# First-batch input products alternating between the two PSUM tensors, with the matching PE waits, DVE rotation operands and weight-mean bank

A Trainium2 kernel in raw Bass, reviewed for correctness before it was run.

## The reference

~~~python
import numpy as np
import jax
import jax.numpy as jnp
def _softmax(x, axis=-1):
    return jax.nn.softmax(x, axis=axis)
def _gelu(x):
    return jax.nn.gelu(x, approximate=True)
def _silu(x):
    return jax.nn.silu(x)
def _sigmoid(x):
    return jax.nn.sigmoid(x)
def _layernorm(x, axis=-1, eps=1e-05):
    m = jnp.mean(x, axis=axis, keepdims=True)
    v = jnp.var(x, axis=axis, keepdims=True)
    return (x - m) / jnp.sqrt(v + eps)
def _scatter_add(tgt, idx, src, axis=0):
    return tgt.at[idx].add(src)
def _segment_sum(src, seg, n):
    return jax.ops.segment_sum(src, seg, n)
kernel_name = 'mk_seq_postln_d1_jaxref_r2_a62a91'
def setup_inputs(seed: int=0):
    np.random.seed(seed)
    _w = jnp.asarray
    def _L0_attn_setup():
        import jax, jax.numpy as jnp
        import numpy as np
        B, L, H, P = (4, 2048, 512, 128)
        def _bin_op(ei, ej):
            A_i, Bu_i = ei
            A_j, Bu_j = ej
            return (A_j * A_i, A_j * Bu_i + Bu_j)
        def _s5(x, log_real, imag, B_real, B_imag, C_real, C_imag, D, log_Delta):
            Lam = jax.lax.complex(-jnp.exp(log_real), imag)
            B_tilde = jax.lax.complex(B_real, B_imag)
            C_tilde = jax.lax.complex(C_real, C_imag)
            Delta = jnp.exp(log_Delta)
            Lambda_bar = jnp.exp(Lam * Delta)
            Lam_safe = jnp.where(jnp.abs(Lam) < 1e-06, jnp.full_like(Lam, 1e-06), Lam)
            B_bar = ((Lambda_bar - 1.0) / Lam_safe)[:, None] * B_tilde
            Bu = x.astype(jnp.complex64) @ B_bar.T
            La = jnp.broadcast_to(Lambda_bar[None, None, :], Bu.shape)
            _, xs = jax.lax.associative_scan(_bin_op, (La, Bu), axis=1)
            ys = jnp.real(xs @ C_tilde.T) + D * x
            return jax.nn.gelu(ys, approximate=False)
        key = jax.random.key(seed)
        ks = jax.random.split(key, 17)
        std_b = 1.0 / H ** 0.5
        std_c = 1.0 / P ** 0.5
        d = {'x': jax.random.normal(ks[0], (B, L, H), dtype=jnp.float32)}
        for i, pfx in enumerate(['fwd', 'bwd']):
            o = 1 + 8 * i
            d[pfx + '_log_real'] = jax.random.normal(ks[o], (P,)) * 0.5
            d[pfx + '_imag'] = jax.random.normal(ks[o + 1], (P,))
            d[pfx + '_B_real'] = jax.random.normal(ks[o + 2], (P, H)) * std_b
            d[pfx + '_B_imag'] = jax.random.normal(ks[o + 3], (P, H)) * std_b
            d[pfx + '_C_real'] = jax.random.normal(ks[o + 4], (H, P)) * std_c
            d[pfx + '_C_imag'] = jax.random.normal(ks[o + 5], (H, P)) * std_c
            d[pfx + '_D'] = jnp.ones((H,), dtype=jnp.float32)
            d[pfx + '_log_Delta'] = jnp.zeros((P,), dtype=jnp.float32)
        return d
    _L0_attn_in = _L0_attn_setup()
    def _L0_ffn_setup():
        import jax, jax.numpy as jnp
        import numpy as np
        EPS = 1e-05
        @jax.custom_vjp
        def ste_quantize(w):
            scale = jnp.maximum(jnp.mean(jnp.abs(w)), EPS)
            return jnp.clip(jnp.round(w / scale), -1.0, 1.0)
        def _ste_fwd(w):
            return (ste_quantize(w), None)
        def _ste_bwd(_, g):
            return (g,)
        ste_quantize.defvjp(_ste_fwd, _ste_bwd)
        key = jax.random.key(seed)
        k1, k2 = jax.random.split(key)
        x = jax.random.normal(k1, (8, 4096, 512), dtype=jnp.float32)
        weight = jax.random.normal(k2, (512, 512), dtype=jnp.float32) * 0.02
        return {'x': x, 'weight': weight}
    _L0_ffn_in = _L0_ffn_setup()
    _d = {'L0_attn_x': _L0_attn_in['x'], 'L0_attn_fwd_log_real': _L0_attn_in['fwd_log_real'], 'L0_attn_fwd_imag': _L0_attn_in['fwd_imag'], 'L0_attn_fwd_B_real': _L0_attn_in['fwd_B_real'], 'L0_attn_fwd_B_imag': _L0_attn_in['fwd_B_imag'], 'L0_attn_fwd_C_real': _L0_attn_in['fwd_C_real'], 'L0_attn_fwd_C_imag': _L0_attn_in['fwd_C_imag'], 'L0_attn_fwd_D': _L0_attn_in['fwd_D'], 'L0_attn_fwd_log_Delta': _L0_attn_in['fwd_log_Delta'], 'L0_attn_bwd_log_real': _L0_attn_in['bwd_log_real'], 'L0_attn_bwd_imag': _L0_attn_in['bwd_imag'], 'L0_attn_bwd_B_real': _L0_attn_in['bwd_B_real'], 'L0_attn_bwd_B_imag': _L0_attn_in['bwd_B_imag'], 'L0_attn_bwd_C_real': _L0_attn_in['bwd_C_real'], 'L0_attn_bwd_C_imag': _L0_attn_in['bwd_C_imag'], 'L0_attn_bwd_D': _L0_attn_in['bwd_D'], 'L0_attn_bwd_log_Delta': _L0_attn_in['bwd_log_Delta'], 'L0_ffn_weight': _L0_ffn_in['weight']}
    _x0 = _d['L0_attn_x']
    _d['L0_attn_x'] = jax.random.normal(jax.random.fold_in(jax.random.key(seed), 1), (4, 2048, 512), dtype=_x0.dtype)
    del _x0
    return _d
def reference(L0_attn_x, L0_attn_fwd_log_real, L0_attn_fwd_imag, L0_attn_fwd_B_real, L0_attn_fwd_B_imag, L0_attn_fwd_C_real, L0_attn_fwd_C_imag, L0_attn_fwd_D, L0_attn_fwd_log_Delta, L0_attn_bwd_log_real, L0_attn_bwd_imag, L0_attn_bwd_B_real, L0_attn_bwd_B_imag, L0_attn_bwd_C_real, L0_attn_bwd_C_imag, L0_attn_bwd_D, L0_attn_bwd_log_Delta, L0_ffn_weight):
    def _L0_attn_ref(x, fwd_log_real, fwd_imag, fwd_B_real, fwd_B_imag, fwd_C_real, fwd_C_imag, fwd_D, fwd_log_Delta, bwd_log_real, bwd_imag, bwd_B_real, bwd_B_imag, bwd_C_real, bwd_C_imag, bwd_D, bwd_log_Delta):
        import jax, jax.numpy as jnp
        import numpy as np
        B, L, H, P = (4, 2048, 512, 128)
        def _bin_op(ei, ej):
            A_i, Bu_i = ei
            A_j, Bu_j = ej
            return (A_j * A_i, A_j * Bu_i + Bu_j)
        def _s5(x, log_real, imag, B_real, B_imag, C_real, C_imag, D, log_Delta):
            Lam = jax.lax.complex(-jnp.exp(log_real), imag)
            B_tilde = jax.lax.complex(B_real, B_imag)
            C_tilde = jax.lax.complex(C_real, C_imag)
            Delta = jnp.exp(log_Delta)
            Lambda_bar = jnp.exp(Lam * Delta)
            Lam_safe = jnp.where(jnp.abs(Lam) < 1e-06, jnp.full_like(Lam, 1e-06), Lam)
            B_bar = ((Lambda_bar - 1.0) / Lam_safe)[:, None] * B_tilde
            Bu = x.astype(jnp.complex64) @ B_bar.T
            La = jnp.broadcast_to(Lambda_bar[None, None, :], Bu.shape)
            _, xs = jax.lax.associative_scan(_bin_op, (La, Bu), axis=1)
            ys = jnp.real(xs @ C_tilde.T) + D * x
            return jax.nn.gelu(ys, approximate=False)
        y_f = _s5(x, fwd_log_real, fwd_imag, fwd_B_real, fwd_B_imag, fwd_C_real, fwd_C_imag, fwd_D, fwd_log_Delta)
        x_flip = jnp.flip(x, axis=1)
        y_b = _s5(x_flip, bwd_log_real, bwd_imag, bwd_B_real, bwd_B_imag, bwd_C_real, bwd_C_imag, bwd_D, bwd_log_Delta)
        return y_f + jnp.flip(y_b, axis=1)
    def _L0_ffn_ref(x, weight):
        import jax, jax.numpy as jnp
        import numpy as np
        EPS = 1e-05
        @jax.custom_vjp
        def ste_quantize(w):
            scale = jnp.maximum(jnp.mean(jnp.abs(w)), EPS)
            return jnp.clip(jnp.round(w / scale), -1.0, 1.0)
        def _ste_fwd(w):
            return (ste_quantize(w), None)
        def _ste_bwd(_, g):
            return (g,)
        ste_quantize.defvjp(_ste_fwd, _ste_bwd)
        w_ternary = ste_quantize(weight)
        scale = jnp.maximum(jnp.mean(jnp.abs(weight)), EPS)
        return jnp.einsum('bsi,oi->bso', x, w_ternary * scale)
    x = L0_attn_x
    x = _layernorm(x + _L0_attn_ref(x, L0_attn_fwd_log_real, L0_attn_fwd_imag, L0_attn_fwd_B_real, L0_attn_fwd_B_imag, L0_attn_fwd_C_real, L0_attn_fwd_C_imag, L0_attn_fwd_D, L0_attn_fwd_log_Delta, L0_attn_bwd_log_real, L0_attn_bwd_imag, L0_attn_bwd_B_real, L0_attn_bwd_B_imag, L0_attn_bwd_C_real, L0_attn_bwd_C_imag, L0_attn_bwd_D, L0_attn_bwd_log_Delta), axis=-1)
    x = _layernorm(x + _L0_ffn_ref(x, L0_ffn_weight), axis=-1)
    return x
_drawn_inputs = setup_inputs
def setup_inputs(seed=0):
    import zlib
    import numpy as np
    out = dict(_drawn_inputs(seed))
    spreads = {'L0_attn_fwd_D': (1.0, 0.2),
     'L0_attn_fwd_log_Delta': (0.0, 0.1),
     'L0_attn_bwd_D': (1.0, 0.2),
     'L0_attn_bwd_log_Delta': (0.0, 0.1)}
    factors = {}
    for name, (base, spread) in spreads.items():
        noise = np.random.default_rng([zlib.crc32(name.encode()), seed]).standard_normal(out[name].shape)
        drawn = base * np.exp(spread * noise) if base else spread * noise
        out[name] = jnp.asarray(drawn.astype(out[name].dtype))
    for name, factor in factors.items():
        out[name] = (out[name] * factor).astype(out[name].dtype)
    return out
~~~

## The kernel before

This version passed the check below.

Parts that the change does not touch are left out, as marked.

~~~python
import concourse.bass as bass
from concourse import mybir
from contextlib import ExitStack
import numpy as np
P = 128
NB, L, H = 4, 2048, 512
T = 512
NK = L // T
HB = H // P
TB = T // P
EPS = 1e-5
LAM_MIN = 1e-6
MAGIC = 12582912.0
TWO_PI = 2 * np.pi
PI_1 = float(np.float32(6.28125))
PI_2 = float(np.float32(TWO_PI - PI_1))
PI_3 = float(np.float32(TWO_PI - PI_1 - PI_2))
PI_DOWN = float(np.nextafter(np.float32(np.pi), np.float32(0)))
F_, B_ = 0, 1
def build(nc, x_d, bt_d, ct_d, wt_d, d_d, par_d, out_d):
    f32, f32r = mybir.dt.float32, mybir.dt.float32r
    ALU = mybir.AluOpType
    ACT = mybir.ActivationFunctionType
    ctx = ExitStack()
    with ctx:
        def sb(name, shape, dt=f32):
            return ctx.enter_context(nc.sbuf_tensor(name, [P] + shape, dt))
        def sem(name):
            return ctx.enter_context(nc.semaphore(name))
        x_a = sb("x_a", [HB, T])
        x_hi = sb("x_hi", [2, HB, T], f32r)
        x_lo = sb("x_lo", [2, HB, T], f32r)
        x_b = sb("x_b", [HB, T])
        bt_hi = sb("bt_hi", [HB, 4, P], f32r)
        bt_lo = sb("bt_lo", [HB, 4, P], f32r)
        ct = sb("ct", [4, H])
        wc = sb("wc", [HB, H], f32r)
        d_sb = sb("d_sb", [2, HB])
        tab_in = sb("tab_in", [2, 2, T])
        tab_out = sb("tab_out", [2, 2, T])
        v_f = sb("v_f", [NK, 2, T])
        st_b = sb("st_b", [NK, 2, T])
        z = sb("z", [2, T])
        st_f = sb("st_f", [2, T])
        prod = sb("prod", [2, 2, T])
        y = sb("y", [2 * HB, T])
        s = sb("s", [HB, T])
# ... lines 48 to 62 left out
        ident = sb("ident", [P])
        over_h = sb("over_h", [P])
        minus_half = sb("minus_half", [TB])
        rho = sb("rho", [2])
        scale = sb("scale", [1])
        pu = ctx.enter_context(nc.psum_tensor("pu", [P, 2, 2, T], f32))
        py = ctx.enter_context(nc.psum_tensor("py", [P, 4, T], f32))
# ... lines 70 to 78 left out
        phase_ready, sincos_ready = sem("phase_ready"), sem("sincos_ready")
        abs_sums, mean_abs, thresholds = sem("abs_sums"), sem("mean_abs"), sem("thresholds")
        ternary_ready, row_means, wc_ready = sem("ternary_ready"), sem("row_means"), sem("wc_ready")
        means_copied = sem("means_copied")
# ... lines 83 to 86 left out
        in_products = sem("in_products")
        zb_ready, outb_products = sem("zb_ready"), sem("outb_products")
        rotated = sem("rotated")
        xb_loaded = sem("xb_loaded")
        zf_ready, outf_products = sem("zf_ready"), sem("outf_products")
        y_done, y_read = sem("y_done"), sem("y_read")
        gelu_ready, s_added = sem("gelu_ready"), sem("s_added")
        s_hi_ready, s_lo_ready = sem("s_hi_ready"), sem("s_lo_ready")
        t_done, t_copied, t_squared = sem("t_done"), sem("t_copied"), sem("t_squared")
        ff_done, w_ready = sem("ff_done"), sem("w_ready")
        stats_ready = sem("stats_ready")
        halves_read, gap_squared, vars_ready = sem("halves_read"), sem("gap_squared"), sem("vars_ready")
        eps_added, var_ready = sem("eps_added"), sem("var_ready")
        rstd_ready, shift_ready = sem("rstd_ready"), sem("shift_ready")
        final_ready, stored = sem("final_ready"), sem("stored")
        def first(b):
            return isinstance(b, int) and b == 0
        def last(b):
            return isinstance(b, int) and b == NB
        def chunk_a(b, k):
            return NK * b + k
        def chunk_b(b, k):
            return NK * (b - 1) + k
        def ahead(b, k):
            return last(b) and 0 < k < NK
        def outputs(b, k):
            here = range(HB if ahead(b, k) else 0, 2 * HB)
            return here, range(HB if ahead(b, k + 1) else 0)
        def following(b, k):
            return (b, k + 1) if k < NK - 1 else (b + 1, 0)
        def slot(b, pos):
            return pos + (b % 2) * (NK - 1 - 2 * pos)
        def rotations(b, k):
            if first(b):
                return 3 * k - 1 if k else 0
            begun = 3 * NK + 1 + 4 * NK * (b - 1)
            if last(b):
                return begun + k
            return begun + (4 * k - 1 if k else 0)
        def forward_ready(b, k):
            if last(b) and k:
                return rotations(b, k)
            return rotations(b, k) - (1 if k == 1 else 2)
        def start(eng, *sems):
            for x in sems:
                eng.sem_inc(x, 16 if x is stored else 1)
        def steps(eng, step):
            for k in range(NK):
                step(0, k)
            with eng.Fori(1, NB) as b:
                for k in range(NK):
                    step(b, k)
            for k in range(NK):
                step(NB, k)
        bt_raw = s[:, :, :].rearrange("p h (c q) -> p h c q", c=4)
        wt_raw = y[:, 0:HB, :]
# ... lines 143 to 156 left out
        gain = sb("gain", [4])
        abs_sum, half_scale, minus_half_scale = (sb(x, [1]) for x in ("abs_sum", "half_scale", "minus_half_scale"))
        block = ctx.enter_context(nc.Block())
        @block.sync
        def _(sp):
            sp.dma_start(par[:, :], par_d).then_inc(par_loaded, 16)
            sp.dma_start(bt_raw, bt_d).then_inc(bt_loaded, 16)
            def load_a(b, k):
                if not (first(b) and k == 0):
                    sp.wait_ge(x_lo_ready, HB * chunk_a(b, k))
                sp.dma_start(x_a[:, :, :], x_d[bass.ds((NK * b) % (NK * NB) + (NK - 1 - k), 1)]
                             .rearrange("o p h t -> p (o h) t")).then_inc(xa_loaded, 16)
            load_a(0, 0)
            def step(b, k):
                if first(b) and k == 0:
                    sp.dma_start(wt_raw, wt_d).then_inc(wt_loaded, 16)
                    sp.dma_start(ct[:, :, :], ct_d).then_inc(out_weights_loaded, 16)
                    sp.dma_start(d_sb[:, :, :], d_d).then_inc(out_weights_loaded, 16)
                if not last(b):
                    load_a(*following(b, k))
                if first(b) and k == NK - 1:
                    sp.dma_start(x_b[:, :, :], x_d[0]).then_inc(xb_loaded, 16)
                if not first(b) and not (last(b) and k == NK - 1):
                    if last(b):
                        sp.wait_ge(y_read, 2 * HB * (chunk_b(b, k) + 1))
                    sp.wait_ge(s_added, 1 + 2 * HB * chunk_b(b, k) + (HB if last(b) else 2 * HB))
                    sp.dma_start(x_b[:, :, :], x_d[bass.ds(chunk_b(b, k) + 1, 1)]
                                 .rearrange("o p h t -> p (o h) t")).then_inc(xb_loaded, 16)
            steps(sp, step)
            sp.wait_ge(stored, 16 + 16 * (NB * NK + 1))
        @block.tensor
        def _(pe):
            start(pe, y_done, ff_done)
            def u_products(b, k, directions=(F_, B_)):
                for d in directions:
                    if first(b) and k and d == B_:
                        pe.wait_ge(outb_products, chunk_a(b, k))
                    elif not (first(b) and k == 0):
                        pe.wait_ge(rotated, rotations(b, k) + (-1 if d == F_ else k > 0))
                    if first(b) and k == 0 and d == F_:
                        pe.wait_ge(bt_hi_ready, 1)
                    for c in range(2):
                        for h in range(HB):
                            if d == 0 and c == 0:
                                pe.wait_ge(x_hi_ready, HB * chunk_a(b, k) + h + 1)
                            nc.tensor.matmul(pu[:, d, c, :], bt_hi[:, h, 2 * d + c, :], x_hi[:, k % 2, h, :],
                                             start=(h == 0), stop=False)
                    if first(b) and k == 0:
                        pe.wait_ge(bt_lo_ready, d + 1)
                    for c in range(2):
                        for h in range(HB):
                            nc.tensor.matmul(pu[:, d, c, :], bt_lo[:, h, 2 * d + c, :], x_hi[:, k % 2, h, :],
                                             start=False, stop=False)
                    for c in range(2):
                        for h in range(HB):
                            if d == 0 and c == 0:
                                pe.wait_ge(x_lo_ready, HB * chunk_a(b, k) + h + 1)
                            mm = nc.tensor.matmul(pu[:, d, c, :], bt_hi[:, h, 2 * d + c, :], x_lo[:, k % 2, h, :],
                                                  start=False, stop=(h == HB - 1))
                    mm.then_inc(u_done, 1)
            def y_products(b, k, directions=(F_, B_)):
                n = chunk_b(b, k)
                for d in directions:
                    if d == F_:
                        pe.wait_ge(rotated, forward_ready(b, k))
                    elif k == 0:
                        pe.wait_ge(rotated, rotations(b, 0))
                    if d == B_ and ahead(b, k) and k > 1:
                        pe.wait_ge(y_read, 2 * HB * (n - 1) + HB)
                    for h in range(HB):
                        if d == B_ and ahead(b, k):
                            acc = pu[:, h // 2, h % 2, :]
                        else:
                            acc = py[:, h, :]
                            if d == F_ and h < 2:
                                pe.wait_ge(w_ready, 1 + TB * n - 1 + h)
                            elif d == F_:
                                pe.wait_ge(t_squared, 1 + TB * n - 3 + h)
                            else:
                                pe.wait_ge(y_read, 2 * HB * n + h + 1)
                        for c in range(2):
                            states = (st_f[:, c, :] if d == F_ else
                                      st_b[:, bass.ds(slot(b - 1, k), 1), c, :].rearrange("p o t -> p (o t)"))
                            mm = nc.tensor.matmul(acc, ct[:, 2 * d + c, P * h:P * h + P], states,
                                                  start=(c == 0), stop=(c == 1))
                        mm.then_inc(y_done, 1)
            def feed_forward(b, k):
                n = chunk_b(b, k)
                pe.wait_ge(y_read, 2 * HB * (n + 1))
                pe.wait_ge(s_added, 1 + 2 * HB * (n + 1))
                if k == 0:
                    pe.wait_ge(wc_ready, HB)
                def transpose(t):
                    if t >= 2:
                        pe.wait_ge(t_squared, 1 + TB * n + t - 1)
                    for h in range(HB):
                        mm = nc.tensor.transpose(py[:, 2 + t % 2, P * h:P * h + P], s[:, h, P * t:P * t + P],
                                                 ident[:, :])
                    mm.then_inc(t_done, 1)
                def high(t):
                    if t >= 2:
                        pe.wait_ge(w_ready, 1 + TB * n + t - 1)
                    for h in range(HB):
                        nc.tensor.matmul(py[:, t % 2, :], s_hi[:, h, P * t:P * t + P], wc[:, h, :],
                                         start=(h == 0), stop=False)
                def low(t):
                    for h in range(HB):
                        if t == 0:
                            pe.wait_ge(s_lo_ready, HB * n + h + 1)
                        mm = nc.tensor.matmul(py[:, t % 2, :], s_lo[:, h, P * t:P * t + P], wc[:, h, :],
                                              start=False, stop=(h == HB - 1))
                    mm.then_inc(ff_done, 1)
                transpose(0)
                pe.wait_ge(s_hi_ready, HB * (n + 1))
                high(0)
                transpose(1)
                high(1)
                low(0)
                low(1)
                for t in range(2, TB):
                    transpose(t)
                    high(t)
                    low(t)
            def mean_setup():
                pe.wait_ge(abs_sums, 1)
                pe.wait_ge(over_h_ready, 1)
                nc.tensor.matmul(py[:, 0, 0:1], over_h[:, :], abs_sum[:, :], start=True, stop=True)\
                  .then_inc(mean_abs, 1)
            def row_means_setup():
                pe.wait_ge(ternary_ready, 1)
                for h in range(HB):
                    mm = nc.tensor.matmul(py[:, 1, :], over_h[:, :], ternary[:, h, :],
                                          start=(h == 0), stop=(h == HB - 1))
                mm.then_inc(row_means, 1)
            def step(b, k):
                if first(b):
                    u_products(b, k)
                elif last(b):
                    y_products(b, k, [F_] if ahead(b, k) else [F_, B_])
                    if ahead(b, k + 1):
                        y_products(b, k + 1, [B_])
                elif k == 0:
                    y_products(b, k, [F_])
                    u_products(b, k, [F_])
                    y_products(b, k, [B_])
                    u_products(b, k, [B_])
                elif k < NK - 1:
                    y_products(b, k)
                    u_products(b, k)
                else:
                    u_products(b, k, [F_])
                    y_products(b, k)
                    u_products(b, k, [B_])
                if not first(b):
                    feed_forward(b, k)
                if first(b) and k == 0:
                    mean_setup()
                if first(b) and k == NK - 1:
                    row_means_setup()
                    pe.wait_ge(means_copied, 1)
                    pe.wait_ge(ct_ready, 1)
                    pe.wait_ge(ident_ready, 2)
            steps(pe, step)
        @block.scalar
        def _(act):
            start(act, t_squared, stored)
            act.wait_ge(theta_ready, 1)
            nc.scalar.activation(first_sin[:, :], first_phase[:, 0, :], ACT.Sin)
            nc.scalar.activation(first_cos, first_phase[:, 1, :], ACT.Sin, scale=-1.0).then_inc(first_sincos, 1)
            act.wait_ge(bt_loaded, 16)
            nc.scalar.activation(bt_hi[:, :, :, :], bt_raw, ACT.Copy).then_inc(bt_hi_ready, 1)
            def tables_setup():
                for d in (F_, B_):
                    act.wait_ge(phase_ready, d + 1)
                    nc.scalar.activation(tab_out[:, d, 1, :], phase[:, d, 0, :], ACT.Sin)
                    nc.scalar.activation(tab_out[:, d, 0, :], phase[:, d, 1, :], ACT.Sin, scale=-1.0)\
                      .then_inc(sincos_ready, 1)
                    if d == F_:
                        act.wait_ge(gain_ready, 1)
                    act.wait_ge(sincos_ready, d + 1)
                    sine = tab_out[:, d, 1, :]
                    nc.scalar.activation(phase[:, d, 0, :], sine, ACT.Identity, scale=gain[:, 2 + d:3 + d])
                    nc.scalar.activation(phase[:, d, 1, :], sine, ACT.Identity, scale=gain[:, d:d + 1])\
                      .then_inc(table_products, 1)
            def weights_setup():
                act.wait_ge(wt_loaded, 16)
                nc.scalar.activation(ternary, wt_raw, ACT.Abs, accum_out=abs_sum[:, :]).then_inc(abs_sums, 1)
                act.wait_ge(out_weights_loaded, 32)
                for c in (1, 3):
                    neg = nc.scalar.activation(ct[:, c, :], ct[:, c, :], ACT.Copy, scale=-1.0)
                neg.then_inc(ct_ready, 1)
            def x_high(b, k):
                if not (first(b) and k < 2):
                    act.wait_ge(u_done, 2 * (chunk_a(b, k) - 1))
                act.wait_ge(xa_loaded, 16 * (chunk_a(b, k) + 1))
                for h in range(HB):
                    nc.scalar.activation(x_hi[:, k % 2, h, :], x_a[:, h, :], ACT.Copy).then_inc(x_hi_ready, 1)
            def final(b, k):
                n = chunk_b(b, k)
                act.wait_ge(shift_ready, n + 1)
                halves = 2 if last(b) and k == NK - 1 else 1
                rows = TB // halves
                for i in range(halves):
                    ts = range(rows * i, rows * (i + 1))
                    for t in ts:
                        fin = nc.scalar.activation(w[:, t, :], w[:, t, :], ACT.Identity,
                                                   bias=shift[:, t:t + 1], scale=rstd[:, t:t + 1])
                    fin.then_inc(final_ready, 1)
                    act.wait_ge(final_ready, n + 1 + i)
# ... lines 366 to 369 left out
            def step(b, k):
                if first(b) and k == 0:
                    tables_setup()
                if not first(b):
                    n = chunk_b(b, k)
                    def s_high(h):
# ... lines 376 to 393 left out
                if first(b) and k == NK - 1:
                    act.wait_ge(row_means, 1)
                    nc.scalar.activation(means, py[:, 1, :], ACT.Copy).then_inc(means_copied, 1)
                if not first(b):
                    for t in range(TB):
                        act.wait_ge(t_done, TB * n + t + 1)
                        act.wait_ge(w_ready, 1 + TB * n + max(t - 1, 0))
                        bank = py[:, 2 + t % 2, :]
                        nc.scalar.activation(s_t[:, t % 2, :], bank, ACT.Copy,
# ... lines 403 to 412 left out
        def _(pool):
            start(pool, s_added)
            count = [0]
            def link(ins):
                count[0] += 1
                ins.then_inc(pool_step, 1)
# ... lines 419 to 422 left out
            nc.gpsimd.tensor_tensor(exps[:, :], e_const[:, :], log_re_delta, ALU.pow).then_inc(exps_ready, 1)
            nc.gpsimd.memset(over_h[:, :], 1.0 / H).then_inc(over_h_ready, 1)
            nc.gpsimd.memset(ident[:, :], 0.0).then_inc(ident_ready, 1)
            pool.wait_ge(ident_ready, 1)
# ... lines 427 to 465 left out
            def weights_low(d):
                pool.wait_ge(bt_hi_ready, 1)
                c = slice(2 * d, 2 * d + 2)
                nc.gpsimd.tensor_tensor(bt_lo[:, :, c, :], bt_raw[:, :, c, :], bt_hi[:, :, c, :].bitcast(f32),
                                        ALU.subtract).then_inc(bt_lo_ready, 1)
            def ternary_setup():
                pool.wait_ge(thresholds, 1)
                link(nc.gpsimd.tensor_scalar(ternary, wt_raw, half_scale[:, :], None, ALU.is_gt))
            def ternary_end():
                link(nc.gpsimd.tensor_scalar(wt_raw, wt_raw, minus_half_scale[:, :], None, ALU.is_lt))
                nc.gpsimd.tensor_tensor(ternary, ternary, wt_raw, ALU.subtract).then_inc(ternary_ready, 1)
            def centre_setup():
                pool.wait_ge(means_copied, 1)
# ... lines 479 to 481 left out
            def x_low(b, k):
                for h in range(HB):
                    pool.wait_ge(x_hi_ready, HB * chunk_a(b, k) + h + 1)
                    nc.gpsimd.tensor_tensor(x_lo[:, k % 2, h, :], x_a[:, h, :], x_hi[:, k % 2, h, :].bitcast(f32),
                                            ALU.subtract)\
# ... lines 487 to 497 left out
            def step(b, k):
                if not first(b):
# ... lines 500 to 503 left out
                    def s_low(h):
                        pool.wait_ge(s_hi_ready, HB * n + h + 1)
                        nc.gpsimd.tensor_tensor(s_lo[:, h, :], s[:, h, :], s_hi[:, h, :].bitcast(f32),
                                                ALU.subtract).then_inc(s_lo_ready, 1)
                    def add(n, j):
                        h = j % HB
# ... lines 510 to 513 left out
                        if j >= HB:
                            pool.wait_ge(s_added, 1 + 2 * HB * n + h + 1)
                        nc.gpsimd.tensor_tensor(s[:, h, :], (x_b if j < HB else s)[:, h, :], y[:, j, :],
                                                ALU.add).then_inc(s_added, 1)
                    for j in here:
                        add(n, j)
                    for h in range(HB):
                        s_low(h)
                if not last(b):
                    x_low(*following(b, k))
                if first(b) and k == NK - 1:
                    centre_setup()
                if first(b) and k == 1:
                    ternary_setup()
                if first(b) and k == 2:
                    ternary_end()
                if not first(b):
                    for j in early[:2]:
                        add(n + 1, j)
# ... lines 533 to 538 left out
        def _(dve):
            start(dve, w_ready)
            count = [0]
            def link(ins):
                count[0] += 1
                ins.then_inc(setup_step, 1)
                dve.wait_ge(setup_step, count[0])
            V = nc.vector
            def tables_setup():
                jv = z
                link(V.memset(st_f[:, 0, :], 1.0))
                link(V.tensor_tensor_scan(jv[:, 0, :], st_f[:, 0, :], st_f[:, 0, :], 0.0, ALU.mult, ALU.add))
                link(V.tensor_copy(jv[:, 1, ::-1], jv[:, 0, :]))
                dve.wait_ge(exps_ready, 1)
                link(V.scalar_tensor_tensor(out=exponent, in0=minus_re, scalar=-1.0, in1=delta,
                                            op0=ALU.mult, op1=ALU.mult))
                V.tensor_tensor(theta, lambda_im, delta, ALU.mult).then_inc(exponent_ready, 1)
                dve.wait_ge(exponent_ready, 1)
                link(V.tensor_scalar(turns, theta, 1 / TWO_PI, MAGIC, ALU.mult, ALU.add))
                link(V.tensor_scalar(turns, turns, MAGIC, None, ALU.subtract))
                for part in (PI_1, PI_2, PI_3):
                    link(V.scalar_tensor_tensor(out=theta, in0=turns, scalar=-part, in1=theta,
                                                op0=ALU.mult, op1=ALU.add))
                phase_1, minus_cophase_1 = first_phase[:, 0, :], first_phase[:, 1, :]
                link(V.tensor_scalar(phase_1, theta, PI_DOWN, -PI_DOWN, ALU.min, ALU.max))
                link(V.scalar_tensor_tensor(out=minus_cophase_1, in0=phase_1, scalar=-1.0, in1=phase_1,
                                            op0=ALU.mult, op1=ALU.max))
                V.tensor_scalar(minus_cophase_1, minus_cophase_1, float(np.pi / 2), None, ALU.subtract)\
                 .then_inc(theta_ready, 1)
                link(V.tensor_copy(th_hi[:, :], theta))
                link(V.tensor_tensor(th_lo, theta, th_hi[:, :].bitcast(f32), ALU.subtract))
                for d in (F_, B_):
                    ph, q = phase[:, d, 0, :], phase[:, d, 1, :]
                    link(V.tensor_scalar(ph, jv[:, d, :], th_hi[:, d:d + 1].bitcast(f32), None, ALU.mult))
                    link(V.tensor_scalar(q, jv[:, d, :], theta[:, d:d + 1], 1 / TWO_PI, ALU.mult, ALU.mult))
                    link(V.tensor_scalar(q, q, MAGIC, MAGIC, ALU.add, ALU.subtract))
                    link(V.scalar_tensor_tensor(out=ph, in0=q, scalar=-PI_1, in1=ph, op0=ALU.mult, op1=ALU.add))
                    link(V.scalar_tensor_tensor(out=ph, in0=q, scalar=-PI_2, in1=ph, op0=ALU.mult, op1=ALU.add))
                    link(V.scalar_tensor_tensor(out=ph, in0=jv[:, d, :], scalar=th_lo[:, d:d + 1], in1=ph,
                                                op0=ALU.mult, op1=ALU.add))
                    link(V.tensor_scalar(ph, ph, PI_DOWN, -PI_DOWN, ALU.min, ALU.max))
                    link(V.scalar_tensor_tensor(out=q, in0=ph, scalar=-1.0, in1=ph, op0=ALU.mult, op1=ALU.max))
                    V.tensor_scalar(q, q, float(np.pi / 2), None, ALU.subtract).then_inc(phase_ready, 1)
                    if d == F_:
                        dve.wait_ge(modulus_ready, 1)
                        V.reciprocal(modulus, modulus).then_inc(inverse_ready, 1)
            def tab_in_setup(d):
                dve.wait_ge(table_products, d + 1)
                if d == F_:
                    dve.wait_ge(gain_ready, 1)
                cos = tab_out[:, d, 0, :]
                V.scalar_tensor_tensor(out=tab_in[:, d, 0, :], in0=cos, scalar=gain[:, d:d + 1],
                                       in1=phase[:, d, 0, :], op0=ALU.mult, op1=ALU.add)
                link(V.scalar_tensor_tensor(out=tab_in[:, d, 1, :], in0=cos, scalar=gain[:, 2 + d:3 + d],
                                            in1=phase[:, d, 1, :], op0=ALU.mult, op1=ALU.subtract))
            def ternary_setup():
                dve.wait_ge(mean_abs, 1)
                link(V.tensor_scalar(scale[:, :], py[:, 0, 0:1], 1.0 / H, EPS, ALU.mult, ALU.max))
                link(V.tensor_scalar(half_scale[:, :], scale[:, :], 0.5, None, ALU.mult))
                V.tensor_scalar(minus_half_scale[:, :], scale[:, :], -0.5, None, ALU.mult).then_inc(thresholds, 1)
            def wide(table):
                return table.to_broadcast([P, 2, T])
            def rotate_in(b, k, d, done):
                rotate_in_products(b, k, d, done)
                rotate_in_sums(b, k, d)
            def rotate_in_products(b, k, d, done):
                n = 2 * chunk_a(b, k) + d
                dve.wait_ge(rotated, done)
                dve.wait_ge(u_done, n + 1)
                V.tensor_tensor(prod[:, 0, :, :], pu[:, d, :, :], wide(tab_in[:, d, 0:1, :]), ALU.mult)
                V.tensor_tensor(pu[:, d, :, :], pu[:, d, :, :], wide(tab_in[:, d, 1:2, :]), ALU.mult)\
                 .then_inc(in_products, 1)
            def rotate_in_sums(b, k, d):
                dve.wait_ge(in_products, 2 * chunk_a(b, k) + d + 1)
                if d == F_:
                    sl = bass.ds(slot(b, NK - 1 - k), 1)
                    re, im = (v_f[:, sl, c, :].rearrange("p o t -> p (o t)") for c in range(2))
                else:
                    im, re = pu[:, B_, 0, :], pu[:, B_, 1, :]
                V.tensor_tensor(re, prod[:, 0, 0, :], pu[:, d, 1, :], ALU.subtract)
                V.tensor_tensor(im, prod[:, 0, 1, :], pu[:, d, 0, :], ALU.add).then_inc(rotated, 1)
            def scan_b(b, k, c, done):
                dve.wait_ge(rotated, done)
                if k == 0:
                    init = 0.0
                else:
                    init = st_b[:, bass.ds(slot(b, NK - k), 1), c, 0:1].rearrange("p o t -> p (o t)")
                v = pu[:, B_, 1 - c, ::-1]
                op = V.tensor_tensor_scan(v, rho[:, B_:B_ + 1].to_broadcast([P, T]), v, init, ALU.mult, ALU.add)
                if c:
                    op.then_inc(zb_ready, 1)
            def out_b(b, k):
                sl = bass.ds(slot(b, NK - 1 - k), 1)
                re, im = (st_b[:, sl, c, :].rearrange("p o t -> p (o t)") for c in range(2))
                if not first(b):
                    dve.wait_ge(y_done, 1 + 2 * HB * (chunk_b(b, k) + 1))
                n = chunk_a(b, k)
                dve.wait_ge(zb_ready, n + 1)
                V.tensor_tensor(prod[:, 0, :, :], pu[:, B_, :, :], wide(tab_out[:, B_, 0:1, :]), ALU.mult)
                sines = prod[:, 1, :, :] if first(b) else pu[:, B_, :, :]
                V.tensor_tensor(sines, pu[:, B_, :, :], wide(tab_out[:, B_, 1:2, :]), ALU.mult)\
                 .then_inc(outb_products, 1)
                dve.wait_ge(outb_products, n + 1)
                V.tensor_tensor(re, prod[:, 0, 1, :], sines[:, 0, :], ALU.subtract)
                V.tensor_tensor(im, prod[:, 0, 0, :], sines[:, 1, :], ALU.add).then_inc(rotated, 1)
            def scan_f(b, k, c, done):
                dve.wait_ge(rotated, done)
                if k == 0:
                    init = 0.0
                else:
                    init = st_f[:, c, T - 1:T]
                sl = bass.ds(slot(b - 1, k), 1)
                op = V.tensor_tensor_scan(z[:, c, :], rho[:, F_:F_ + 1].to_broadcast([P, T]),
                                          v_f[:, sl, c, :].rearrange("p o t -> p (o t)"), init, ALU.mult, ALU.add)
                if c:
                    op.then_inc(zf_ready, 1)
            def out_f(b, k):
                n = chunk_b(b, k)
                dve.wait_ge(zf_ready, n + 1)
                V.tensor_tensor(prod[:, 0, :, :], z[:, :, :], wide(tab_out[:, F_, 0:1, :]), ALU.mult)
                V.tensor_tensor(prod[:, 1, :, :], z[:, :, :], wide(tab_out[:, F_, 1:2, :]), ALU.mult)\
                 .then_inc(outf_products, 1)
                dve.wait_ge(outf_products, n + 1)
                V.tensor_tensor(st_f[:, 0, :], prod[:, 0, 0, :], prod[:, 1, 1, :], ALU.subtract)
                V.tensor_tensor(st_f[:, 1, :], prod[:, 0, 1, :], prod[:, 1, 0, :], ALU.add).then_inc(rotated, 1)
            def read_y(b, k, j):
                n = chunk_b(b, k)
                half, h = divmod(j, HB)
                d = 1 - half if ahead(b, k) else half
                bank = pu[:, h // 2, h % 2, :] if ahead(b, k) and d == B_ else py[:, h, :]
                if j == 0:
                    dve.wait_ge(xb_loaded, 16 * (n + 1))
                if k:
                    dve.wait_ge(s_added, 1 + 2 * HB * n - (2 * HB - 1 - j))
                elif j == 0:
                    dve.wait_ge(s_added, 1 + 2 * HB * n)
                dve.wait_ge(y_done, 1 + 2 * HB * n + j + 1)
                V.scalar_tensor_tensor(out=y[:, j, :], in0=x_b[:, h, :], scalar=d_sb[:, d, h:h + 1],
                                       in1=bank, op0=ALU.mult, op1=ALU.add).then_inc(y_read, 1)
            def result(b, k, t):
# ... lines 679 to 682 left out
                dve.wait_ge(ff_done, 1 + TB * n + t + 1)
                V.scalar_tensor_tensor(out=w[:, t, :], in0=py[:, t % 2, :], scalar=scale[:, 0:1],
                                       in1=s_t[:, t % 2, :], op0=ALU.mult, op1=ALU.add).then_inc(w_ready, 1)
            def moments(b, k, t):
# ... lines 687 to 689 left out
            def variances(b, k):
                n = chunk_b(b, k)
                dve.wait_ge(stats_ready, TB * (n + 1))
                dve.wait_ge(t_squared, 1 + TB * (n + 1))
                V.tensor_tensor(mean_gap[:, :], stats[:, :, 1], stats[:, :, 4], ALU.subtract)
                V.tensor_tensor(mean_sum[:, :], stats[:, :, 1], stats[:, :, 4], ALU.add).then_inc(halves_read, 1)
                V.tensor_tensor(sq_sum[:, :], stats[:, :, 2], stats[:, :, 5], ALU.add)
# ... lines 697 to 705 left out
                dve.wait_ge(vars_ready, n + 1)
                V.scalar_tensor_tensor(out=var_e[:, :], in0=var_s[:, :], scalar=EPS, in1=var_w[:, :],
                                       op0=ALU.mult, op1=ALU.add).then_inc(eps_added, 1)
                dve.wait_ge(eps_added, n + 1)
                V.tensor_scalar(var_e[:, :], var_e[:, :], 1 / H, EPS * EPS, ALU.mult, ALU.add).then_inc(var_ready, 1)
            def backward(b, k, done):
                scan_b(b, k, 0, done)
# ... lines 713 to 723 left out
            def first_sequence(k, done):
                if k:
                    backward(0, k - 1, done)
                    done += 1
                rotate_in(0, k, F_, done)
                if k == 0:
                    tab_in_setup(B_)
                if k < NK - 1:
                    rotate_in(0, k, B_, done + 1)
                else:
                    forward(1, 0, done + 1)
                    rotate_in(0, k, B_, done + 2)
                    backward(0, k, done + 3)
                if k == 0:
# ... lines 738 to 806 left out
def kernel(**inputs):
# ... lines 808 to 824 left out
    args = [nc.dram_tensor(f"{n}_dram", v.shape, _mybir.dt.from_np(v.dtype), kind="ExternalInput").ap()
            for n, v in arrays.items()]
    out = nc.dram_tensor("out_dram", (NB * NK, T, H), _mybir.dt.float32, kind="ExternalOutput").ap()
# ... lines 828 to 831 left out
~~~

## The change

During the first batch no output products run, so the four banks of `py` are idle but for the weight-mean and row-mean matmuls of the setup. The change lets the input products of even chunks use `py` and those of odd chunks use `pu`, so that TensorE can compute one chunk while VectorE still rotates and scans the previous one. `u_banks` selects the tensor for every producer and consumer. The PE waits now look two chunks back, and the weight-mean matmul moves to a `pu` bank with a `thresholds` wait guarding its reuse. `out_b` keeps its sine products in place in PSUM for all batches.

~~~diff
--- before.py
+++ after.py
@@ -111,8 +111,12 @@
             return last(b) and 0 < k < NK
         def outputs(b, k):
             here = range(HB if ahead(b, k) else 0, 2 * HB)
             return here, range(HB if ahead(b, k + 1) else 0)
+        def u_banks(b, k):
+            if first(b) and k % 2 == 0:
+                return py[:, :, :].rearrange("p (d c) t -> p d c t", d=2)
+            return pu[:, :, :, :]
         def following(b, k):
             return (b, k + 1) if k < NK - 1 else (b + 1, 0)
         def slot(b, pos):
             return pos + (b % 2) * (NK - 1 - 2 * pos)
@@ -187,32 +191,35 @@
         @block.tensor
         def _(pe):
             start(pe, y_done, ff_done)
             def u_products(b, k, directions=(F_, B_)):
+                u = u_banks(b, k)
                 for d in directions:
-                    if first(b) and k and d == B_:
-                        pe.wait_ge(outb_products, chunk_a(b, k))
-                    elif not (first(b) and k == 0):
+                    if first(b) and k >= 2:
+                        pe.wait_ge(rotated, rotations(b, k - 1) - (2 if d == F_ else 0))
+                    elif not first(b):
                         pe.wait_ge(rotated, rotations(b, k) + (-1 if d == F_ else k > 0))
+                    if first(b) and k == 1 and d == B_:
+                        pe.wait_ge(thresholds, 1)
                     if first(b) and k == 0 and d == F_:
                         pe.wait_ge(bt_hi_ready, 1)
                     for c in range(2):
                         for h in range(HB):
                             if d == 0 and c == 0:
                                 pe.wait_ge(x_hi_ready, HB * chunk_a(b, k) + h + 1)
-                            nc.tensor.matmul(pu[:, d, c, :], bt_hi[:, h, 2 * d + c, :], x_hi[:, k % 2, h, :],
+                            nc.tensor.matmul(u[:, d, c, :], bt_hi[:, h, 2 * d + c, :], x_hi[:, k % 2, h, :],
                                              start=(h == 0), stop=False)
                     if first(b) and k == 0:
                         pe.wait_ge(bt_lo_ready, d + 1)
                     for c in range(2):
                         for h in range(HB):
-                            nc.tensor.matmul(pu[:, d, c, :], bt_lo[:, h, 2 * d + c, :], x_hi[:, k % 2, h, :],
+                            nc.tensor.matmul(u[:, d, c, :], bt_lo[:, h, 2 * d + c, :], x_hi[:, k % 2, h, :],
                                              start=False, stop=False)
                     for c in range(2):
                         for h in range(HB):
                             if d == 0 and c == 0:
                                 pe.wait_ge(x_lo_ready, HB * chunk_a(b, k) + h + 1)
-                            mm = nc.tensor.matmul(pu[:, d, c, :], bt_hi[:, h, 2 * d + c, :], x_lo[:, k % 2, h, :],
+                            mm = nc.tensor.matmul(u[:, d, c, :], bt_hi[:, h, 2 * d + c, :], x_lo[:, k % 2, h, :],
                                                   start=False, stop=(h == HB - 1))
                     mm.then_inc(u_done, 1)
             def y_products(b, k, directions=(F_, B_)):
                 n = chunk_b(b, k)
@@ -279,12 +286,13 @@
                     low(t)
             def mean_setup():
                 pe.wait_ge(abs_sums, 1)
                 pe.wait_ge(over_h_ready, 1)
-                nc.tensor.matmul(py[:, 0, 0:1], over_h[:, :], abs_sum[:, :], start=True, stop=True)\
+                nc.tensor.matmul(pu[:, 1, 1, 0:1], over_h[:, :], abs_sum[:, :], start=True, stop=True)\
                   .then_inc(mean_abs, 1)
             def row_means_setup():
                 pe.wait_ge(ternary_ready, 1)
+                pe.wait_ge(rotated, rotations(0, NK - 1) - 1)
                 for h in range(HB):
                     mm = nc.tensor.matmul(py[:, 1, :], over_h[:, :], ternary[:, h, :],
                                           start=(h == 0), stop=(h == HB - 1))
                 mm.then_inc(row_means, 1)
@@ -592,9 +600,9 @@
                 link(V.scalar_tensor_tensor(out=tab_in[:, d, 1, :], in0=cos, scalar=gain[:, 2 + d:3 + d],
                                             in1=phase[:, d, 1, :], op0=ALU.mult, op1=ALU.subtract))
             def ternary_setup():
                 dve.wait_ge(mean_abs, 1)
-                link(V.tensor_scalar(scale[:, :], py[:, 0, 0:1], 1.0 / H, EPS, ALU.mult, ALU.max))
+                link(V.tensor_scalar(scale[:, :], pu[:, 1, 1, 0:1], 1.0 / H, EPS, ALU.mult, ALU.max))
                 link(V.tensor_scalar(half_scale[:, :], scale[:, :], 0.5, None, ALU.mult))
                 V.tensor_scalar(minus_half_scale[:, :], scale[:, :], -0.5, None, ALU.mult).then_inc(thresholds, 1)
             def wide(table):
                 return table.to_broadcast([P, 2, T])
@@ -604,27 +612,29 @@
             def rotate_in_products(b, k, d, done):
                 n = 2 * chunk_a(b, k) + d
                 dve.wait_ge(rotated, done)
                 dve.wait_ge(u_done, n + 1)
-                V.tensor_tensor(prod[:, 0, :, :], pu[:, d, :, :], wide(tab_in[:, d, 0:1, :]), ALU.mult)
-                V.tensor_tensor(pu[:, d, :, :], pu[:, d, :, :], wide(tab_in[:, d, 1:2, :]), ALU.mult)\
+                u = u_banks(b, k)[:, d, :, :]
+                V.tensor_tensor(prod[:, 0, :, :], u, wide(tab_in[:, d, 0:1, :]), ALU.mult)
+                V.tensor_tensor(u, u, wide(tab_in[:, d, 1:2, :]), ALU.mult)\
                  .then_inc(in_products, 1)
             def rotate_in_sums(b, k, d):
                 dve.wait_ge(in_products, 2 * chunk_a(b, k) + d + 1)
+                u = u_banks(b, k)[:, d, :, :]
                 if d == F_:
                     sl = bass.ds(slot(b, NK - 1 - k), 1)
                     re, im = (v_f[:, sl, c, :].rearrange("p o t -> p (o t)") for c in range(2))
                 else:
-                    im, re = pu[:, B_, 0, :], pu[:, B_, 1, :]
-                V.tensor_tensor(re, prod[:, 0, 0, :], pu[:, d, 1, :], ALU.subtract)
-                V.tensor_tensor(im, prod[:, 0, 1, :], pu[:, d, 0, :], ALU.add).then_inc(rotated, 1)
+                    im, re = u[:, 0, :], u[:, 1, :]
+                V.tensor_tensor(re, prod[:, 0, 0, :], u[:, 1, :], ALU.subtract)
+                V.tensor_tensor(im, prod[:, 0, 1, :], u[:, 0, :], ALU.add).then_inc(rotated, 1)
             def scan_b(b, k, c, done):
                 dve.wait_ge(rotated, done)
                 if k == 0:
                     init = 0.0
                 else:
                     init = st_b[:, bass.ds(slot(b, NK - k), 1), c, 0:1].rearrange("p o t -> p (o t)")
-                v = pu[:, B_, 1 - c, ::-1]
+                v = u_banks(b, k)[:, B_, 1 - c, ::-1]
                 op = V.tensor_tensor_scan(v, rho[:, B_:B_ + 1].to_broadcast([P, T]), v, init, ALU.mult, ALU.add)
                 if c:
                     op.then_inc(zb_ready, 1)
             def out_b(b, k):
@@ -633,15 +643,14 @@
                 if not first(b):
                     dve.wait_ge(y_done, 1 + 2 * HB * (chunk_b(b, k) + 1))
                 n = chunk_a(b, k)
                 dve.wait_ge(zb_ready, n + 1)
-                V.tensor_tensor(prod[:, 0, :, :], pu[:, B_, :, :], wide(tab_out[:, B_, 0:1, :]), ALU.mult)
-                sines = prod[:, 1, :, :] if first(b) else pu[:, B_, :, :]
-                V.tensor_tensor(sines, pu[:, B_, :, :], wide(tab_out[:, B_, 1:2, :]), ALU.mult)\
-                 .then_inc(outb_products, 1)
+                u = u_banks(b, k)[:, B_, :, :]
+                V.tensor_tensor(prod[:, 0, :, :], u, wide(tab_out[:, B_, 0:1, :]), ALU.mult)
+                V.tensor_tensor(u, u, wide(tab_out[:, B_, 1:2, :]), ALU.mult).then_inc(outb_products, 1)
                 dve.wait_ge(outb_products, n + 1)
-                V.tensor_tensor(re, prod[:, 0, 1, :], sines[:, 0, :], ALU.subtract)
-                V.tensor_tensor(im, prod[:, 0, 0, :], sines[:, 1, :], ALU.add).then_inc(rotated, 1)
+                V.tensor_tensor(re, prod[:, 0, 1, :], u[:, 0, :], ALU.subtract)
+                V.tensor_tensor(im, prod[:, 0, 0, :], u[:, 1, :], ALU.add).then_inc(rotated, 1)
             def scan_f(b, k, c, done):
                 dve.wait_ge(rotated, done)
                 if k == 0:
                     init = 0.0
~~~

## The check

The check is the build for the chip, then a run in the instruction-level simulator with its race detector on. The run must end, and the outputs must be finite and agree with the reference within bounds. The ways it can end:

A. it passes
B. a data race: two accesses to the same memory (SBUF, PSUM or DRAM) that nothing orders, a PSUM bank conflict among them
C. a semaphore race: a wait that different increments can meet, or an increment or clear that is not ordered with a wait and can change what the wait sees
D. deadlock or hang: instructions wait on each other for ever, whether the build finds the cycle, the simulator stops, or the run times out
E. NaN or inf turns up in an output or on the way
F. wrong values: finite, but they differ from the reference by more than the check allows
G. a read of memory that was never written or still holds another tile's data, or an access out of bounds
H. the build refuses the kernel: no space, an operand or instruction that the hardware rules do not allow, or a check of the builder such as low-precision accumulation
I. the chip stops the program with an error

## The review, before the run

**Counting `rotated` in the first batch (highest risk).** Only DVE increments it, once per `rotate_in_sums`, `out_b` or `out_f`. `first_sequence` gives this order:

- k=0: F gives 1, B gives 2.
- k=1: `backward(0, 0)` gives 3, F gives 4, B gives 5.
- k=2: `backward(0, 1)` gives 6, F gives 7, B gives 8.
- k=3: `backward(0, 2)` gives 9, F gives 10, `forward(1, 0)` gives 11, B gives 12, `backward(0, 3)` gives 13.

This agrees with `3 * k - 1` being the count before sequence k begins, and with `rotations(1, 0)` = 13.

**When each bank set becomes free.** Chunk k now overwrites the banks of chunk k-2.

- The F banks are free after `rotate_in(0, k-2, F_)`. That is 1 for k=2 and 4 for k=3.
- The B banks are scanned in place by `scan_b`. `out_b` then reads them, writes the sines into them (`V.tensor_tensor(u, u, ...)`) and reads those in its sums. They are free only at the `rotated` increment of `backward(0, k-2)`, which is 3 for k=2 and 6 for k=3.

The new wait is `rotations(b, k - 1) - (2 if d == F_ else 0)`:

| | needed | waited |
|---|---|---|
| k=2 F | 1 | 0 |
| k=2 B | 3 | 2 |
| k=3 F | 4 | 3 |
| k=3 B | 6 | 5 |

Every row is one short. `rotations(b, k-1)` stops before `backward(0, k-2)`, which is the first work of sequence k-1.

**Does something else order them?**

- k=2 F: probably yes. PE has already passed `pe.wait_ge(thresholds, 1)`. DVE signals that after both k=0 rotations, if `ternary_setup` sits in the elided `if k == 0:` body.
- k=2 B: no. `thresholds` precedes `backward(0, 0)` on DVE. The other PE waits before this point are `bt_hi_ready`, `bt_lo_ready`, `abs_sums`, `over_h_ready`, `x_hi_ready` and `x_lo_ready`, fed by the load, ACT and Pool chain, and no visible line makes that chain wait for `backward(0, 0)`. The old `outb_products` wait was removed. The matmul with `start=(h == 0)` into `py[:, 2:4]` is therefore unordered against the scans and `out_b` of chunk 0. Both engines share those banks, so this is also a possible bank collision under the Trainium skill's "PSUM — Partial Sum Buffer".
- k=3 F and B have the same gap on `pu`.

Timing may hide the k=2 case, because PE has 48 matmuls to run after `thresholds`. That is not an order. A wait for 2 is met by the B rotation of chunk 0, before its scan starts.

**Checked and found safe.**

- Mean matmul: `pu[:, 1, 1, 0:1]` is written after u(0,0), which is in `py`. DVE reads it before `thresholds`, and PE waits for that before u(0,1,B).
- That wait makes no cycle: the DVE work before it needs from PE only `u_done` 1 and 2 and `mean_abs`.
- `row_means_setup` waits for 8 - 1 = 7, exactly the F rotation of chunk 2, so `py[:, 1]` is free. PE holds for `means_copied` before reusing it.
- Hand-over to b=1: u F waits for 12 and B for 13. Chunk 3 (odd, in `pu`) frees its banks at 10 and 13.
- `y_products(1, 0)` waits for 11. The `py` banks of chunk 2 are free at 7 and 9.
- `u_banks` with a loop register falls to `pu`, so later batches keep their banks.
- Shapes: `"p (d c) t -> p d c t"` with d=2 gives [P, 2, 2, T], and each matmul output is still one 2 KiB bank.
- Operands: each DVE instruction has at most one PSUM tensor input, and in-place products already existed in `rotate_in` and in later batches.
- `u_done` counts are unchanged. Each group starts with `start=True` in its own bank, so there is no stale accumulation or unwritten read.
- Numerics are unchanged, because the same fp32 products pass through PSUM.

**Least trusted place:** the `first(b) and k >= 2` wait in `u_products`, first for d == B_ at k=2. It needs one more increment for both directions.

Chances: A 4%, B 87%, C 2%, D 2%, E 0.5%, F 3%, G 0.5%, H 0.5%, I 0.5%.

Forecast: B.

## The result

The version failed with a data race.

~~~text
PsumBankConflict: PSUM bank conflict (core 0): PE WRITE(py) and the earlier DVE READ(py) both use PSUM bank 6, partitions 0-31, and nothing orders them: the earlier instruction is DVE instruction #54 and engine PE is only synchronized with DVE instructions through #49. Two engines may not access one 2048-byte PSUM bank within the same 32-partition quadrant at the same time, reads included and whether or not their bytes overlap (here partitions 0-127 on DVE and 0-127 on PE): the bank is one single-ported RAM per partition and the hardware does not arbitrate. On trn2 the NEFF runs to completion and NRT reports TRAINIUM_NC_ERROR_TYPE_PSUM_COLLISION (NRT_EXEC_COMPLETED_WITH_ERR, code 1004), a colliding read can return corrupted data and a colliding Activation or DVE write is mostly dropped; measured for every pairing of a PE write, an Activation read or write and a DVE read or write in one block, clean across quadrants and across banks. Order the two with a semaphore wait, or put them on different banks. (neuron-cc's scheduler fences such pairs, in a pass concourse does not run; Tile serializes the accesses to each PSUM bank.)
Prior Instruction I-2968 : DVE TensorTensor wait:S[outb_products]>=1 out=[dt.float32@st_b_set+3072:[[4096, 128], [1, 512]]] in=[dt.float32@prod_set+512:[[2048, 128], [1, 512]], dt.float32@py_set+1024:[[2048, 128], [1, 512]]] op=AluOpType.subtract 
Current Instruction I-341 :  PE Matmult wait:S[rotated]>=2 out=[dt.float32@py_set+1024:[[2048, 128], [1, 512]]] in=[dt.float32r@x_hi_set:[[4096, 128], [1, 512]], dt.float32r@bt_hi_set+256:[[2048, 128], [1, 128]]] start_tensor_calc=True stop_tensor_calc=False tile_size=(128, 128) tile_position=(0, 0) 
~~~

## The repair

A later version passed the same check. Against the failing version:

~~~diff
--- before.py
+++ after.py
@@ -189,19 +189,19 @@
             steps(sp, step)
             sp.wait_ge(stored, 16 + 16 * (NB * NK + 1))
         @block.tensor
         def _(pe):
             start(pe, y_done, ff_done)
             def u_products(b, k, directions=(F_, B_)):
                 u = u_banks(b, k)
                 for d in directions:
                     if first(b) and k >= 2:
-                        pe.wait_ge(rotated, rotations(b, k - 1) - (2 if d == F_ else 0))
+                        pe.wait_ge(rotated, rotations(b, k - 1) + (-1 if d == F_ else 1))
                     elif not first(b):
                         pe.wait_ge(rotated, rotations(b, k) + (-1 if d == F_ else k > 0))
                     if first(b) and k == 1 and d == B_:
                         pe.wait_ge(thresholds, 1)
                     if first(b) and k == 0 and d == F_:
                         pe.wait_ge(bt_hi_ready, 1)
                     for c in range(2):
                         for h in range(HB):
                             if d == 0 and c == 0:
~~~

## Why

**The fault.** `u_banks` gives even first-batch chunks `py` and odd ones `pu`, so chunk 2 overwrites the banks of chunk 0. The wait meant to guard this is

`pe.wait_ge(rotated, rotations(b, k - 1) - (2 if d == F_ else 0))`

For k=2 and d == B_ it asks for `rotations(0, 1)` = 3·1 - 1 = 2. The two increments are the F and B rotations of chunk 0. `backward(0, 0)` is the first work of sequence 1. It scans chunk 0's B banks in place, multiplies them in `out_b`, and brings the third increment only with its last sum. The wait is one short.

**How the message follows.** The PE matmult waits for `S[rotated]>=2`. It writes `py_set+1024`, which is py[:, 2] = u[:, 1, 0], with weights at `bt_hi_set+256`, that is 2·d + c = 2. It is the first matmul of the B group of chunk 2.

The DVE instruction waits for `S[outb_products]>=1`, reads `py_set+1024` and writes `st_b_set+3072`, which is slot 3. It is `V.tensor_tensor(re, prod[:, 0, 1, :], u[:, 0, :], ALU.subtract)` in `out_b(0, 0)`. It is also the last DVE access of that bank for chunk 0, because the following sum reads u[:, 1, :].

The DVE numbers agree with a count of the printed compute instructions:

- `tables_setup` is 34, its reciprocal included.
- `tab_in_setup(F_)`, taken as called once, ends at 36.
- The F rotation ends at 40, `tab_in_setup(B_)` at 42 and the B rotation at 46.
- `ternary_setup` ends at 49.
- Two scans, two products and the subtract make 50 to 54.

On this count #49 is the instruction that raises `thresholds`, which PE awaited at chunk 1. Reaching 2 on `rotated` adds nothing later, so #50 to #54 stay unordered.

An `outb_products` wait moved one chunk further back, to `chunk_a(b, k) - 1`, would not have been enough either. The sines now stay in PSUM, so the sums of that chunk read the bank after that semaphore rises. Left at `chunk_a(b, k)`, the old wait would have named the products of the next chunk, which DVE issues after those sums. The instruction named by the tool is one of those sums.

**The repair.** The one changed line adds `(-1 if d == F_ else 1)`. B now waits for 3 at k=2 and 6 at k=3, the increments of `backward(0, 0)` and `backward(0, 1)`. F waits for 1 and 4, the F rotations of chunks 0 and 1.

The B value at k=2 removes the reported conflict. It is a true order, since the increment rides on the last sum of `out_b`. No cycle follows: on the printed lines, what the awaited work needs from PE is the input products of chunks 0 and 1 and the weight-mean matmul, all of which PE issued earlier.

The B value at k=3 closes the same gap on `pu`. The F value at k=3 rises from 3 to 4, the F rotation of chunk 1, which no other printed PE wait before that point covers. The F value at k=2 adds no order on the count above, as `thresholds` at #49 already lies behind the F rotation. No run tested these values separately.

The mean matmul in `pu`, its `thresholds` wait and the wait in `row_means_setup` are untouched by the repair and did not cause the failure.

**Not settled.** The count assumes that the lines left out hold no other DVE compute instruction before #54. The run stopped at the first conflict, so the k=3 gaps were not reported. Whether the two accesses would overlap in time is not shown.

## On a chip

Yes, if timing lets the two meet: the Trainium skill's "PSUM — Partial Sum Buffer" reports that a TensorE write beside a VectorE access of one bank and quadrant raises a collision error, mostly returns wrong data to the reader and mostly drops a VectorE write, while the run still ends. By the code, matmuls that ran ahead of `backward(0, 0)` would also replace chunk 0's values before they were scanned. How often PE would get there early is not shown.

## The review in hindsight

The forecast was right, and so was the place: `first(b) and k >= 2`, "first for d == B_ at k=2". The deciding step was to list every `rotated` increment of the first batch in DVE order and set "needed" beside "waited" for each direction. It gave 3 against 2, and the run reported exactly a wait of 2. The repair waits for the four values in the review's needed column.

A second useful step was to ask whether another wait ordered the pair. The review saw that `thresholds` comes before `backward(0, 0)`, which fits the tool's "only synchronized with DVE instructions through #49". It left the F case at k=2 as "probably yes". A count of the printed DVE instructions supports that answer, subject to the lines left out. There is no real flaw in the argument.

## What to carry to other kernels

When a buffer becomes double-buffered, list the semaphore's increments in the producer's order and find the one that belongs to the last access of the old contents, separately for each sub-buffer. A count taken at the start of a step does not include work that the step does first on the previous contents. When an intermediate moves into the shared bank, a release that was sufficient before may now come too early. On PSUM, check the order per bank and quadrant, reads included.
